# A change to a kernel

A Trainium2 kernel in raw Bass. Each change is traced through the code before it is run; then its result is given, and at the end why.

## The inputs

From the reference program:

~~~python
kernel_name = 'mk_xattn_ffn_d4_seqx_r4_d018c2'
~~~

The reference program's inputs, by name, type and shape:

~~~text
x: float32 [8, 256, 256]
ctx_1024: float32 [8, 256, 256]
mask_BxS2_bk0: bool [8, 256]
mask_Bx1xSxS2_bf0: bool [8, 1, 256, 256]
L0_xattn_Wk: float32 [256, 256]
L0_xattn_Wq: float32 [256, 256]
L0_xattn_Wv: float32 [256, 256]
L0_xattn_Wo: float32 [256, 256]
L0_ffn_gate_w: float32 [256, 8]
L0_ffn_w1: float32 [8, 256, 1024]
L0_ffn_b1: float32 [8, 1024]
L0_ffn_w2: float32 [8, 1024, 256]
L0_ffn_b2: float32 [8, 256]
L1_xattn_ln_x_w: float32 [256]
L1_xattn_ln_x_b: float32 [256]
L1_xattn_ln_l_w: float32 [256]
L1_xattn_ln_l_b: float32 [256]
L1_xattn_Wq: float32 [256, 512]
L1_xattn_Wkv: float32 [256, 1024]
L1_xattn_q_scale: float32 [64]
L1_xattn_k_scale: float32 [64]
L1_xattn_Wo: float32 [512, 256]
L1_xattn_ln_o_w: float32 [256]
L1_xattn_ln_o_b: float32 [256]
L1_ffn_W_in: float32 [256, 1024]
L1_ffn_b_in: float32 [1024]
L1_ffn_W_out: float32 [1024, 256]
L1_ffn_b_out: float32 [256]
L2_xattn_ln_media_w: float32 [256]
L2_xattn_ln_media_b: float32 [256]
L2_xattn_ln_lat_w: float32 [256]
L2_xattn_ln_lat_b: float32 [256]
L2_xattn_Wq: float32 [256, 512]
L2_xattn_Wk: float32 [256, 512]
L2_xattn_Wv: float32 [256, 512]
L2_xattn_Wout: float32 [512, 256]
L2_ffn_Wg: float32 [256, 8]
L2_ffn_bg: float32 [8]
L2_ffn_W1: float32 [8, 256, 512]
L2_ffn_b1: float32 [8, 512]
L2_ffn_W2: float32 [8, 512, 256]
L2_ffn_b2: float32 [8, 256]
L3_xattn_wq_w: float32 [256, 256]
L3_xattn_wq_b: float32 [256]
L3_xattn_wk_w: float32 [256, 256]
L3_xattn_wk_b: float32 [256]
L3_xattn_wv_w: float32 [256, 256]
L3_xattn_wv_b: float32 [256]
L3_xattn_wo_w: float32 [256, 256]
L3_xattn_wo_b: float32 [256]
L3_xattn_ln_g: float32 [256]
L3_xattn_ln_b: float32 [256]
L3_ffn_w1: float32 [1024, 256]
L3_ffn_b1: float32 [1024]
L3_ffn_w2: float32 [256, 1024]
L3_ffn_b2: float32 [256]
~~~

## The kernel

This version passes the check below. Parts that the changes do not touch are left out, as marked.

~~~python
import numpy as np
import concourse.bass as bass
import concourse.mybir as mybir
from contextlib import ExitStack
ACT = mybir.ActivationFunctionType
ALU = mybir.AluOpType
AX = mybir.AxisListType
F32 = mybir.dt.float32
F32R = mybir.dt.float32r
BF16 = mybir.dt.bfloat16
U8 = mybir.dt.uint8
I32 = mybir.dt.int32
# ... lines 13 to 23 left out
def _lay_rows():
    o = 0
    for name, n in (("low", 256), ("lob", 256), ("bout", 256), ("bk", 256), ("bv", 256), ("bo", 256),
                    ("lng", 256), ("lnb", 256), ("fb1", 1024), ("fb2", 256), ("bg", 8)):
# ... lines 28 to 33 left out
    def __init__(self, sem, step=1, base=0):
        self.sem, self.step, self.base = sem, step, base
    def after(self, n):
        return Flag(self.sem, self.step, self.base + n * self.step)
class Seat:
    def __init__(self, e, sem):
        self.e, self.sem, self.n, self.met = e, sem, 0, {}
    def wait_ge(self, flag, n):
        value = flag.base + n * flag.step
        if n > 0 and self.met.get(id(flag.sem), 0) < value:
            self.e.wait_ge(flag.sem, value)
            self.met[id(flag.sem)] = value
# ... lines 46 to 49 left out
    def settle(self, n=None):
        n = self.n if n is None else n
# ... lines 52 to 54 left out
    def chain(self, ins):
        self.mark(ins)
        self.settle()
# ... lines 58 to 61 left out
    def bank(self, k):
        return self.banks[self.at[k] % len(self.banks)]
# ... lines 64 to 66 left out
def region(base, own=F32):
    state = [0]
    def take(words, dt=own, **dims):
# ... lines 70 to 72 left out
        if dt is not own:
# ... lines 74 to 84 left out
class Core:
    def __init__(self, nc, io, out, ctx):
# ... lines 87 to 90 left out
        self.stat_of = {}
        sb = self.sb
        self.X = sb("X", [128, 16, 256])
# ... lines 94 to 108 left out
        self.st = sb("st", [128, 8, 6])
        self.mv = sb("mv", [128, 16, 2])
        self.mv2 = sb("mv2", [128, 16, 2])
        self.cmv = sb("cmv", [128, 16, 2])
        self.crs = sb("crs", [128, 16])
        self.rs = sb("rs", [128, 16])
# ... lines 115 to 123 left out
    def arena(self, name, words, dt=F32):
        if self.scope is None:
# ... lines 126 to 130 left out
    def flag(self, name, events=0, step=1):
        if name not in self.flags:
            self.flags[name] = Flag(self.ctx.enter_context(self.nc.semaphore(name)), step)
            self.used[name] = 0
        f = self.flags[name].after(self.used[name])
        self.used[name] += events
        return f
# ... lines 138 to 140 left out
        o, _ = COLS[name]
        return self.cols[:, o + j:o + j + 1]
    def row(self, name):
        o, n = ROWS[name]
        return self.rows[:, o:o + n]
    def bank(self, i):
        return self.banks[i][:, :]
    def stats(self, v, dst, src, t, flag=None):
        v.chain(v.e.bn_stats(self.st[:, t % 8, :], src))
        ins = v.e.bn_aggr(dst, self.st[:, t % 8, :])
        if flag is not None:
            ins.then_inc(flag.sem, 1)
    def rstd(self, g, dst, var, n, flag, eps=1e-5, op=ALU.add):
        g.chain(g.e.tensor_scalar(dst, var, eps, None, op))
        g.e.tensor_tensor(dst, dst, self.nhalf[:, 0:n], ALU.pow).then_inc(flag.sem, 1)
    def residual(self, v, t, src, heir, flag=None):
        if flag is None:
            v.chain(v.e.tensor_tensor(self.X[:, t, :], src, self.X[:, t, :], ALU.add))
        else:
            v.e.tensor_tensor(self.X[:, t, :], src, self.X[:, t, :], ALU.add).then_inc(flag[0].sem, 1)
            v.wait_ge(*flag)
        if heir:
            self.stats(v, self.mv[:, t, :], self.X[:, t, :], t, self.stat_of[heir] if t % 4 == 3 else None)
class Fence:
    def __init__(self, k, own=("pe", "dv", "ac", "po")):
# ... lines 166 to 175 left out
class Norm:
    def __init__(self, k, tag, slots, affine=None, twice=False, fresh=False, hook=None):
# ... lines 178 to 180 left out
        self.rsd = k.flag("n_rs", 4)
        self.tok = k.flag("n_tok", 4)
        self.tr = k.flag("n_tr", 8)
        self.ha = k.flag("n_ha", 4)
        self.hd = k.flag("n_hd", 4)
        k.stat_of[tag] = self.stat
# ... lines 187 to 193 left out
    def pe(self, t, behind=None):
        k = self.k
        for g in range(4):
# ... lines 197 to 199 left out
            for c in range(2):
                b = k.banks[(2 * g + c) % 4]
                if g >= 2:
                    t.wait_ge(self.ha if c == 0 else self.hd, g - 1)
                for j in range(4):
                    ins = t.e.transpose(b[:, j * 128:(j + 1) * 128], self.keep(4 * g + j)[:, c * 128:(c + 1) * 128], k.ident[:, :])
                ins.then_inc(self.tr.sem, 1)
            if behind and g:
                behind(g - 1)
        if behind:
            behind(3)
    def dv(self, v, amid=None):
        k = self.k
        for what, g in self.order():
# ... lines 214 to 216 left out
            elif what == "stat" and self.fresh:
                v.wait_ge(k.setup.x[g], 1)
                for t in T:
                    ins = v.e.bn_stats(k.st[:, t % 8, :], k.X[:, t, :])
                v.chain(ins)
                for t in T:
                    ins = v.e.bn_aggr(k.mv[:, t, :], k.st[:, t % 8, :])
                ins.then_inc(self.stat.sem, 1)
                k.setup.group_dv(v, g)
            elif what == "norm":
                v.wait_ge(self.rsd, g + 1)
                if 4 * g >= len(self.slots):
                    v.wait_ge(self.tr, 2 * (g - len(self.slots) // 4) + 2)
                    if self.hook:
                        v.settle()
                for t in T:
                    ins = v.e.tensor_scalar(self.keep(t), k.X[:, t, :], k.mv[:, t, 0:1], k.rs[:, t:t + 1], ALU.subtract, ALU.mult)
                ins.then_inc(self.tok.sem, 1)
                if amid and g == 0:
                    amid()
            elif what == "turn":
                if self.hook:
                    v.wait_ge(self.tok, g + 1)
                    for t in T:
                        self.hook(v, t, self.keep(t))
                v.wait_ge(self.tr, 2 * g + 2)
                o, i = k.HT[:, 1, g * 512:(g + 1) * 512], k.bank((2 * g + 1) % 4)
                if self.affine:
                    w, b = self.affine
                    ins = v.e.tensor_scalar(o, i, k.col(w, 1), k.col(b, 1), ALU.mult, ALU.add)
# ... lines 247 to 255 stand in the diff
            o, i = k.HT[:, 0, g * 512:(g + 1) * 512], k.bank((2 * g) % 4)
            if self.affine:
                w, b = self.affine
                ins = a.e.activation(o, i, ACT.Identity, scale=k.col(w, 0), bias=k.col(b, 0))
# ... lines 260 to 268 stand in the diff
                g.chain(g.e.tensor_scalar(dst, var, 1.0 + eps, eps * eps, ALU.mult, ALU.add))
# ... lines 270 to 275 stand in the diff
class Setup:
    def __init__(self, k):
        self.k = k
        self.idn, self.cst, self.causal = k.dma("b2", 1), k.dma("cst", 4), k.dma("mk", 1)
        self.x, self.ctx = [k.dma(f"gather{i}", 1) for i in range(4)], [k.dma(f"gather{i}", 1) for i in range(4, 8)]
        self.w0, self.rows, self.gates = k.dma("w0", 4), k.dma("rows", 1), k.dma("gw", 2)
        self.z0, self.z2 = k.dma("z0", 3), k.dma("z2", 5)
        self.made = k.flag("made", 1)
        self.tr, self.ca, self.cd = k.flag("ctx_tr", 8), k.flag("ctx_a", 4), k.flag("ctx_d", 4)
        self.cst_ = k.flag("ctx_stat", 1)
        self.crs = k.flag("ctx_rs", 1)
        self.ctx0 = k.WB[:, 0:4096].rearrange("p (t d) -> p t d", t=16)
# ... lines 288 to 291 left out
    def sp(self, s):
# ... lines 293 to 295 left out
        for g in range(4):
            s.e.dma_start(k.X[:, 4 * g:4 * g + 4, :], x[:, 4 * g:4 * g + 4, :]).then_inc(self.x[g].sem, 16)
# ... lines 298 to 303 left out
        s.e.dma_start(k.rows[:, :], io["rows"].to_broadcast([128, NROW])).then_inc(self.rows.sem, 16)
# ... lines 305 to 308 left out
        for name, blank, flag in (("sorted_h0", "blank0", self.z0), ("sorted_h2", "blank2", self.z2)):
# ... lines 310 to 313 left out
    def po(self, g):
        g.wait_ge(self.made, 1)
# ... lines 316 to 324 left out
    def group_dv(self, v, g):
        v.wait_ge(self.tr, 2 * g + 2)
        v.e.tensor_copy(self.k.ctxT[:, 1, g * 512:(g + 1) * 512], self.k.bank(4 + (2 * g + 1) % 4)).then_inc(self.cd.sem, 1)
    def stats_dv(self, v, i):
        k, T = self.k, (2 * i, 2 * i + 1)
        if i < 8:
            for t in T:
                ins = v.e.bn_stats(k.st[:, t % 8, :], self.ctx0[:, t, :])
            v.chain(ins)
            for t in T:
                ins = v.e.bn_aggr(k.cmv[:, t, :], k.st[:, t % 8, :])
# ... lines 336 to 344 left out
    def ac(self, a):
        c = self.k.io["ctx"].rearrange("(t p) d -> p t d", p=128)
        for g in range(4):
            a.e.dma_start(self.ctx0[:, 4 * g:4 * g + 4, :], c[:, 4 * g:4 * g + 4, :]).then_inc(self.ctx[g].sem, 16)
    def group_ac(self, a, g):
        a.wait_ge(self.tr, 2 * g + 1)
# ... lines 351 to 353 left out
    def group_pe(self, t, g):
        k = self.k
        t.wait_ge(self.ctx[g], 1)
        for c in range(2):
# ... lines 358 to 362 left out
            ins.then_inc(self.tr.sem, 1)
    def between(self, g):
        return (0, 1, 2) if g == 0 else (3,) if g == 1 else ()
class Layer0Attention:
    QUADS = 32
    def __init__(self, k):
# ... lines 369 to 373 left out
        self.norm = Norm(k, "l0", tiles(rb(2048, t=8, d=256)), fresh=True)
# ... lines 375 to 379 left out
        self.O = [rb(1024, q=4, n=256) for _ in range(2)]
# ... lines 381 to 388 left out
        self.opd, self.ores = f("outp", 8), f("res", 8)
# ... lines 390 to 409 left out
    def free(self, t, key):
        was = self.T.before(key)
        if was is None:
# ... lines 413 to 436 left out
    def pe_piece(self, t, kind, b, j):
        k, u = self.k, self.k.setup
        bk = k.bank(self.T.bank((kind, b, j)))
# ... lines 440 to 456 left out
        elif kind == "ot":
            t.wait_ge(self.oev, 2 * b + 2)
            for q in range(4):
                ins = t.e.transpose(bk[:, q * 128:(q + 1) * 128], self.O[b % 2][:, q, j * 128:(j + 1) * 128], k.ident[:, :])
# ... lines 461 to 505 left out
        b, c, o, _ = self.heads(n)
# ... lines 507 to 516 left out
    def values(self, t, n):
        b, _, _, heads = self.heads(n)
# ... lines 519 to 523 left out
        O = self.k.bank(4)
        for j in range(2):
            for x, h in enumerate(heads):
                ins = t.e.matmul(O[32 * x:32 * x + 32, n % 2 * 256:n % 2 * 256 + 256], self.V[b % 2][:, j, h, :],
# ... lines 528 to 534 left out
        bk = k.bank(self.T.bank((kind, b, j)))
# ... lines 536 to 549 left out
    def ac(self, a):
        k = self.k
        self.norm.ac(a)
        a.wait_ge(k.setup.cst, 4)
        for p in self.first:
            self.ac_piece(a, *p)
        for n, (mid, end) in enumerate(self.steps):
            for x in range(4):
                if n < self.QUADS:
                    u = 4 * n + x
                    P, m = self.P[u % 8], 2 * (u % 8)
                    a.wait_ge(self.maxed, u + 1)
                    for h in range(2):
                        ins = a.e.activation(P[:, h * 256:(h + 1) * 256], P[:, h * 256:(h + 1) * 256], ACT.Exp, scale=-1.0,
                                             bias=self.mx[:, m + h:m + h + 1])
                    ins.then_inc(self.exped.sem, 1)
                if x == 2:
                    for p in mid:
                        self.ac_piece(a, *p)
                for y in {1: (0, 1), 3: (3,)}.get(x, ()):
                    u = 4 * (n - 1) + y
                    if 0 <= u < 4 * self.QUADS:
                        self.turn_out(a, u)
                        a.e.activation(self.PT[y], k.bank(self.T.bank(("unit", u, 0))), ACT.Copy).then_inc(self.pt.sem, 1)
            for p in end:
                self.ac_piece(a, *p)
            if n >= 3 and n % 2:
                b, h = divmod((n - 3) // 2, 2)
                a.wait_ge(self.pved, n - 1)
                a.wait_ge(self.ott, 2 * (b - 1))
                a.e.activation(self.O[b % 2][:, 2 * h:2 * h + 2, :], k.bank(4).rearrange("p (q n) -> p q n", q=2), ACT.Copy).then_inc(self.oev.sem, 1)
        for p in self.last:
            self.ac_piece(a, *p)
    def dv_piece(self, v, kind, b, j):
        k = self.k
        bk = k.bank(self.T.bank((kind, b, j)))
# ... lines 586 to 593 left out
        elif kind == "ot":
# ... lines 595 to 599 left out
            v.e.tensor_tensor(self.On[:, j, :].rearrange("p (n d) -> p n d", d=16), o[:, :, 0:16],
                              rc.rearrange("p (n o) -> p n o", o=1).to_broadcast([128, 16, 16]), ALU.mult).then_inc(self.onrm.sem, 1)
        elif kind == "out":
            v.wait_ge(self.opd, b + 1)
            k.residual(v, 2 * b, bk[:, 0:256], "e0")
            k.residual(v, 2 * b + 1, bk[:, 256:512], "e0", (self.ores, b + 1))
# ... lines 606 to 639 left out
    def po(self, g):
        self.norm.po(g)
        self.k.setup.factors(g)
    def sp(self, s):
        pass
class Experts:
    SHIFTED, SELECTED, PLACED, KNOWN, GATED = 1, 2, 3, 4, 5
    def __init__(self, k, tag, heir, ff, topk, nt, temp, bias, nwb):
        self.k, self.tag, self.heir, self.ff, self.topk, self.nt, self.temp, self.bias, self.nwb = \
            k, tag, heir, ff, topk, nt, temp, bias, nwb
# ... lines 650 to 654 left out
        self.Hn = A[:, 10752:14880].rearrange("p (t d) -> p t d", t=16)
        self.norm = Norm(k, tag, tiles(self.Hn[:, :, 0:256]))
# ... lines 657 to 674 left out
        self.ys, self.first_gelu = [r(256) for _ in range(3)], r(1)
# ... lines 676 to 696 left out
    def pe(self, t):
# ... lines 698 to 702 left out
        bk, n = k.bank(7), self.n
# ... lines 704 to 714 left out
        for i in range(self.nt):
# ... lines 716 to 721 left out
            if self.biased(i) is not None:
# ... lines 723 to 731 left out
        k, bk = self.k, self.k.bank(7)
# ... lines 733 to 739 left out
    def turn_pe(self, t, i):
# ... lines 741 to 745 left out
        if self.biased(i) is not None:
# ... lines 747 to 767 left out
    def ac(self, a):
        k, nf, nq = self.k, self.nf, self.nq
        self.fence.pass_(a, "ac")
        self.norm.ac(a)
        a.wait_ge(self.routing, self.SHIFTED)
        a.e.activation(self.E, self.E, ACT.Exp).then_inc(self.exped.sem, 1)
        a.e.activation(self.first_gelu, k.nhalf[:, 0:1], ACT.Gelu)
        for i in range(self.nt):
            w, g = self.w[i % self.nwb], self.gb[i % 2]
            a.wait_ge(self.dn, i - 1)
            for q in range(nq):
                at = i * nq + q
                a.wait_ge(self.up_q, at + 1)
                for j in range(4):
                    ft = 4 * q + j
                    a.e.activation(g[:, ft, :], k.bank(at % 4)[:, j * 128:(j + 1) * 128], ACT.Gelu,
                                   bias=w[:, 4 * self.ff + ft:4 * self.ff + ft + 1]).then_inc(self.gel.sem, 1)
    def over(self, x):
        return x.rearrange("p (t o) -> p t o", o=1).to_broadcast([128, 16, 8])
    def select(self, v):
        k, e, L, E, M, S = self.k, v.e, self.L, self.E, self.M, self.S
        topk, m1, bc = self.topk, self.m1, self.over
        revb = k.rev[:, :].rearrange("p (o e) -> p o e", o=1).to_broadcast([128, 16, 8])
        v.wait_ge(self.logits, 1)
        lg = k.bank(7)[:, 0:128].rearrange("p (t e) -> p t e", e=8)
        if self.bias is not None:
            v.chain(e.tensor_tensor(L, lg, self.bias.rearrange("p (o e) -> p o e", o=1).to_broadcast([128, 16, 8]), ALU.add))
# ... lines 795 to 797 left out
        v.chain(e.tensor_reduce(m1, L, AX.X, ALU.max))
        e.tensor_tensor(E, L, bc(m1), ALU.subtract).then_inc(self.routing.sem, 1)
        for c in range(topk):
            if c:
                v.chain(e.tensor_scalar(S[:, 0, :, :], M[:, c - 1, :, :], -3.0e38, None, ALU.mult))
                v.chain(e.tensor_tensor(L, L, S[:, 0, :, :], ALU.add))
                v.chain(e.tensor_reduce(m1, L, AX.X, ALU.max))
            v.chain(e.tensor_tensor(M[:, c, :, :], L, bc(m1), ALU.is_equal))
            v.chain(e.tensor_tensor(M[:, c, :, :], M[:, c, :, :], revb, ALU.mult))
            v.chain(e.tensor_reduce(m1, M[:, c, :, :], AX.X, ALU.max))
            v.chain(e.tensor_tensor(M[:, c, :, :], M[:, c, :, :], bc(m1), ALU.is_equal))
    def worth(self, v):
# ... lines 810 to 812 left out
        v.chain(e.tensor_reduce(d, E, AX.X, ALU.add))
        v.chain(e.reciprocal(d, d))
        v.chain(e.tensor_tensor(E, E, bc(d), ALU.mult))
        for c in range(topk):
            v.chain(e.tensor_tensor(S[:, c, :, :], E, M[:, c, :, :], ALU.mult))
            v.chain(e.tensor_reduce(gv[:, c, :], S[:, c, :, :], AX.X, ALU.add))
# ... lines 819 to 828 left out
    def route(self, v):
# ... lines 830 to 833 left out
        bk = k.bank(7)
# ... lines 835 to 844 left out
        v.chain(e.tensor_tensor(exc, inc, tot, ALU.subtract))
        v.chain(e.tensor_tensor(exc, exc, pre, ALU.add))
        v.chain(e.tensor_scalar(nb[0], inc[:, n - 1, :], 63.5, 1.0 / 128, ALU.add, ALU.mult))
        v.chain(e.tensor_scalar(nb[0], nb[0], MAGIC, MAGIC, ALU.add, ALU.subtract))
# ... lines 849 to 856 left out
        v.chain(e.tensor_tensor(nb[0], T, nb[0], ALU.subtract))
        v.chain(e.tensor_scalar(nb[0], nb[0], 128.0, None, ALU.mult))
        v.chain(e.tensor_tensor(exc, exc, nb[0].rearrange("p (o e) -> p o e", o=1).to_broadcast([128, n, 8]), ALU.add))
        v.chain(e.tensor_tensor(exc, exc, Mf, ALU.mult))
        v.chain(e.tensor_reduce(self.posf, exc, AX.X, ALU.add))
        e.tensor_copy(self.pos, self.posf).then_inc(self.routing.sem, 1)
        v.chain(e.tensor_tensor(self.cmpb[0:1, :, :], T[0:1, :].rearrange("p (o e) -> p o e", o=1).to_broadcast([1, nt, 8]),
                                k.iota[0:1, 0:nt].rearrange("p (i o) -> p i o", o=1).to_broadcast([1, nt, 8]), ALU.is_le))
        v.chain(e.tensor_reduce(self.exf[0:1, :], self.cmpb[0:1, :, :], AX.X, ALU.add))
        e.tensor_scalar(self.ex[0:1, :], self.exf[0:1, :], 7.0, None, ALU.min).then_inc(self.routing.sem, 1)
    def dv(self, v):
# ... lines 868 to 880 left out
        for i in range(nt):
# ... lines 882 to 887 left out
            v.e.tensor_copy(self.ys[i % 3], k.bank(4 + i % 2)[:, 0:256]).then_inc(self.yc.sem, 1)
            for other in self.beside:
                other.step_dv(v, i)
    def finish(self, v, g):
# ... lines 892 to 903 left out
        ins.then_inc(k.stat_of[self.heir].sem, 1)
# ... lines 905 to 914 left out
    def po(self, g):
        k, n = self.k, self.n
        self.fence.pass_(g, "po")
        self.norm.po(g)
        g.wait_ge(self.routing, self.PLACED)
        g.wait_ge(*self.cleared)
        g.wait_ge(self.norm.tok, 4)
        for c in range(self.topk):
            g.wait_ge(self.sc, 16 * c)
            g.chain(g.e.tensor_copy(self.Hn[:, :, 256:258].bitcast(I32),
                                    k.ids[:, c, :].rearrange("p (t o) -> p t o", o=1).to_broadcast([128, 16, 2])))
            for t in range(16):
                g.e.indirect_dma_start(out=self.h, out_offset=bass.IndirectOffsetOnAxis(ap=self.pos[:, c * 16 + t:c * 16 + t + 1], axis=0),
                                       in_=self.Hn[:, t, :], in_offset=None).then_inc(self.sc.sem, 16)
        for i in range(self.nt):
            g.wait_ge(self.yc, i + 1)
            g.e.indirect_dma_start(out=self.y, out_offset=bass.IndirectOffsetOnAxis(ap=self.place[:, i:i + 1], axis=0),
                                   in_=self.ys[i % 3], in_offset=None).then_inc(self.ay[i % 3].sem, 16)
# ... lines 933 to 966 left out
class Perceiver:
    N = 128
    def __init__(self, k, which, heir, affine_x, affine_z):
        self.k, self.which, self.heir, self.affine_x = k, which, heir, affine_x
# ... lines 971 to 973 left out
        self.norm = Norm(k, f"p{which}", tiles(keep.rearrange("p (t d) -> p t d", t=8)), affine_z, twice=True)
# ... lines 975 to 998 left out
        if which == 1:
            self.sq, self.ssd, self.rn, self.nrm, self.zt = (f(n, 48) for n in ("p_sq", "p_ss", "p_rn", "p_nrm", "ztr"))
            self.ost, self.orn, self.oy, self.oa = f("ost", 8), f("orn", 8), f("oy", 8), f("oa", 8)
# ... lines 1002 to 1048 left out
    def free_m(self, t, key):
        was = self.M.before(key)
        if was is None:
# ... lines 1052 to 1061 left out
    def free_z(self, seat, key):
        was = self.Z.before(key)
        if was is None:
# ... lines 1065 to 1070 left out
    def rows_of(self, seat, b, j):
        k = self.k
        if j == 0:
            seat.wait_ge(self.cxe, b + 1)
            return self.xT[b % 2]
        self.norm.ready(seat, 2 * b)
        return k.HT[:, :, b * 256:b * 256 + 256]
    def pe_piece(self, t, kind, g, j, s):
# ... lines 1079 to 1099 left out
        elif s == 0:
# ... lines 1101 to 1106 left out
            x = self.rows_of(t, b, half)
# ... lines 1108 to 1118 left out
        elif s == 3:
            z, T, e = self.kn[self.Z.bank(key)], k.bank(5), 3 * g + j
            was = self.U.before(key)
            if was is not None:
# ... lines 1123 to 1177 left out
    def ac_piece(self, a, kind, g, j, s):
        k, key = self.k, (kind, g, j)
        if kind == "context":
            if s == 2:
                w, bias = self.affine_x
# ... lines 1183 to 1187 left out
                for c in range(2):
                    ins = a.e.activation(self.xT[g % 2][:, c, :], bk[:, c * 256:(c + 1) * 256], ACT.Identity,
                                         scale=k.col(w, c), bias=k.col(bias, c))
# ... lines 1191 to 1210 left out
    def ac(self, a):
        k = self.k
        self.fence.pass_(a, "ac")
        for p in self.early:
            self.ac_piece(a, *p)
        self.norm.ac(a)
        for p in self.first:
            self.ac_piece(a, *p)
        for i in range(0, self.N + 4, 2):
            for x in range(2):
                if i < self.N:
                    m = (i + x) % 4
                    P = self.P[m]
                    a.wait_ge(self.maxed, i + x + 1)
                    if self.which == 1:
                        ins = a.e.activation(P, P, ACT.Exp, scale=-1.0, bias=self.mx[:, m:m + 1], accum_out=self.sm[:, m:m + 1])
                    else:
                        a.wait_ge(self.turned, i + x - 3)
                        ins = a.e.activation(P, k.bank(x), ACT.Exp, bias=self.mx[:, m:m + 1], accum_out=self.sm[:, m:m + 1])
                    ins.then_inc(self.exped.sem, 1)
            for x in range(2):
                for at in (i + x, i + x + 0.5):
                    for p in self.pieces(at):
                        self.ac_piece(a, *p)
                u = i - 2 + x
                if 0 <= u < self.N:
                    _, _, h, o = self.of_unit(u)
                    a.wait_ge(self.turned, u + 1)
                    a.wait_ge(self.pved, u // 4 - 1)
                    a.e.activation(self.PT[u // 4 % 2][o][:, :, h * 128:(h + 1) * 128], k.bank(2 + u % 2).rearrange("p (k n) -> p k n", k=4),
                                   ACT.Copy).then_inc(self.pt.sem, 1)
            if i % 8 == 2 and 0 <= i - 10 < self.N:
                b, hg = divmod((i - 10) // 8, 2)
                a.wait_ge(self.pved, (i - 10) // 4 + 2)
                a.wait_ge(self.opm, b)
                a.e.activation(self.OT[:, 2 * hg:2 * hg + 2, :], k.bank(4).rearrange("p (c n) -> p c n", c=2), ACT.Copy).then_inc(self.oev.sem, 1)
    def dv_piece(self, v, kind, g, j, s):
        k, key = self.k, (kind, g, j)
        if kind == "context":
            if s == 0:
                v.wait_ge(self.ax, g + 1)
                v.wait_ge(k.setup.crs, 1)
                for i in range(2):
                    t = 2 * g + i
                    ins = v.e.tensor_scalar(self.xn[:, i, :], self.xn[:, i, :], k.cmv[:, t, 0:1], k.crs[:, t:t + 1], ALU.subtract, ALU.mult)
                ins.then_inc(self.cxn.sem, 1)
        elif kind == "out":
            if self.which == 2:
                if s == 2:
                    bk = k.bank(self.M.bank(key))
                    v.wait_ge(self.opm, g + 1)
                    k.residual(v, 2 * g, bk[:, 0:256], self.heir)
                    k.residual(v, 2 * g + 1, bk[:, 256:512], self.heir, (self.opx, g + 1))
                return
            bk = k.bank(self.M.bank(key))
            if s == 2:
                v.wait_ge(self.opm, g + 1)
                k.stats(v, k.mv2[:, 2 * g, :], bk[:, 0:256], 0)
                k.stats(v, k.mv2[:, 2 * g + 1, :], bk[:, 256:512], 1, self.ost)
            elif s == 3:
                y = self.kn[self.Z.bank(key)]
                v.wait_ge(self.ost, g + 1)
                v.wait_ge(self.orn, g + 1)
                self.free_z(v, key)
                for i in range(2):
                    t = 2 * g + i
                    ins = v.e.tensor_scalar(y[:, i * 256:(i + 1) * 256], bk[:, i * 256:(i + 1) * 256], k.mv2[:, t, 0:1], k.rs[:, t:t + 1],
                                            ALU.subtract, ALU.mult)
                ins.then_inc(self.oy.sem, 1)
            elif s == 5:
                y = self.kn[self.Z.bank(key)]
                v.wait_ge(self.oa, g + 1)
                k.residual(v, 2 * g, y[:, 0:256], self.heir)
                k.residual(v, 2 * g + 1, y[:, 256:512], self.heir, (self.opx, g + 1))
        elif j < 3:
            e = 3 * g + j
            if self.which == 1 and s == 1:
                v.wait_ge(self.sq, e + 1)
                v.wait_ge(self.nrm, e - 2)
                v.e.tensor_reduce(self.ss[e % 3], self.kn[self.Z.bank(key)].rearrange("p (h d) -> p h d", h=8), AX.X, ALU.add).then_inc(self.ssd.sem, 1)
            elif self.which == 1 and s == 2:
# ... lines 1292 to 1294 left out
                v.e.tensor_tensor(z, k.bank(self.M.bank(key)).rearrange("p (h d) -> p h d", h=8),
                                  self.ss[e % 3].rearrange("p (h o) -> p h o", o=1).to_broadcast([128, 8, 64]), ALU.mult).then_inc(self.nrm.sem, 1)
# ... lines 1297 to 1338 left out
    def largest(self, v, u):
# ... lines 1340 to 1347 left out
        else:
            v.wait_ge(self.exped, u - 3)
            v.e.tensor_reduce(self.mx[:, m:m + 1], k.bank(u % 2), AX.X, ALU.max, negate=True).then_inc(self.maxed.sem, 1)
    def po_piece(self, q, kind, g, j, s):
# ... lines 1352 to 1359 left out
        elif kind == "out" and s == 2:
            q.wait_ge(self.ost, g + 1)
            k.rstd(q, k.rs[:, 2 * g:2 * g + 2], k.mv2[:, 2 * g:2 * g + 2, 1], 2, self.orn)
        elif kind == "out" and s == 4:
            y = self.kn[self.Z.bank((kind, g, j))]
            q.wait_ge(self.oy, g + 1)
            for i in range(2):
                v = y[:, i * 256:(i + 1) * 256]
                q.chain(q.e.tensor_tensor(v, v, k.row("low"), ALU.mult))
                ins = q.e.tensor_tensor(v, v, k.row("lob"), ALU.add)
# ... lines 1370 to 1372 left out
    def mask(self, q, b):
# ... lines 1374 to 1376 left out
        q.e.tensor_scalar(self.mb[b % 2][:, 0:256], self.mk[:, b * 256:(b + 1) * 256], 1.0, BIG, ALU.subtract, ALU.mult).then_inc(self.masked.sem, 1)
    def po(self, q):
        self.fence.pass_(q, "po")
        if self.which == 1:
            q.wait_ge(self.k.setup.rows, 1)
            for b in range(2):
                ins = q.e.memset(self.mb[b][:, 256:512], 0.0)
            ins.then_inc(self.mzero.sem, 1)
            self.mask(q, 0)
        self.norm.po(q)
        if self.which == 1:
            for p in self.first:
                self.po_piece(q, *p)
            for i in range(2 * self.N + 8):
                for p in self.pieces(i / 2):
                    self.po_piece(q, *p)
            for p in self.last:
                self.po_piece(q, *p)
# ... lines 1395 to 1397 left out
    def sp_first(self, s):
        self.fence.meet(s, "sp")
        self.load_context(s, 0)
        if self.which == 1:
            s.e.dma_start(self.mk, self.k.io["mask1"].to_broadcast([128, 2048])).then_inc(self.a_mk.sem, 16)
# ... lines 1403 to 1422 left out
class Layer1Ffn(Beside):
    def __init__(self, k, heir):
        self.k, self.heir = k, heir
# ... lines 1426 to 1428 left out
        self.norm = Norm(k, "f1", tiles(r(2048, t=8, d=256)), hook=self.absmax)
# ... lines 1430 to 1441 left out
        self.dn, self.res = f("down", 16), f("res", 16)
# ... lines 1443 to 1446 left out
    def absmax(self, v, t, s):
        v.mark(v.e.tensor_reduce(self.am[:, t:t + 1], s, AX.X, ALU.max, apply_absolute_value=True))
    def pe(self, t):
# ... lines 1450 to 1474 left out
        for n in range(4):
            for j in range(4):
                i = 4 * n + j
                bk = k.bank(4 + i % 3)
                t.wait_ge(self.res, i - 2)
# ... lines 1480 to 1490 left out
    def spread_dv(self, v, dst, src, nth):
        b = self.k.bank(7)
        v.settle()
        v.e.tensor_reduce(dst, src, AX.X, ALU.max).then_inc(self.amax.sem, 1)
        v.wait_ge(self.amt, 2 * nth - 1)
        v.e.tensor_reduce(dst[0:1, :], b[0:1, 0:128], AX.X, ALU.max).then_inc(self.amr.sem, 1)
# ... lines 1497 to 1499 left out
    def step_dv(self, v, i):
        e, aw, sw, iw = v.e, self.aw, self.sw, self.iw
        if i in (0, 1):
            v.wait_ge(*self.ready_w)
            v.mark(e.tensor_reduce(aw[:, 8 * i:8 * i + 8], (self.WI, self.WO)[i], AX.X, ALU.max, apply_absolute_value=True))
# ... lines 1505 to 1510 left out
        elif 3 <= i < 19:
# ... lines 1512 to 1515 left out
            if c < 8:
                ins = e.tensor_scalar(w, w, MAGIC, None, ALU.subtract)
            else:
                ins = e.tensor_scalar(w, w, MAGIC, iw[:, c:c + 1], ALU.subtract, ALU.mult)
            if i == 18:
                ins.then_inc(self.wdone.sem, 1)
    def parts(self, v, n):
        u, hi, lo = self.xr[n % 2], self.XP[:, :, n, 0, :], self.XP[:, :, n, 1, :]
        v.chain(v.e.tensor_scalar(hi, u, MAGIC, None, ALU.subtract))
        v.e.scalar_tensor_tensor(out=lo, in0=u, scalar=MAGIC, in1=hi, op0=ALU.subtract, op1=ALU.subtract).then_inc(self.hq.sem, 1)
    def rounded(self, v, i):
        h = self.hid[i // 4][:, i % 4 * 2:i % 4 * 2 + 2, :]
        v.wait_ge(self.hrd, i + 1)
        v.e.tensor_scalar(h, h, MAGIC, self.sc[:, 5:6], ALU.subtract, ALU.mult).then_inc(self.hidq.sem, 1)
    def dv(self, v):
# ... lines 1531 to 1538 left out
        v.wait_ge(self.norm.ha, 4)
# ... lines 1540 to 1542 left out
        for n in range(4):
            for f in range(8):
# ... lines 1545 to 1548 left out
                ins = e.tensor_reduce(self.gm[:, 8 * n + f:8 * n + f + 1], self.hid[n][:, f, :], AX.X, ALU.max, apply_absolute_value=True)
# ... lines 1550 to 1557 left out
        for n in range(4):
            for j in range(4):
# ... lines 1560 to 1562 left out
                v.chain(e.tensor_tensor(k.X[:, t, :], k.X[:, t, :], k.row("bout"), ALU.add))
                v.wait_ge(self.dn, t + 1)
                k.residual(v, t, k.bank(4 + t % 3)[:, 0:256], self.heir, (self.res, t + 1))
    def ac(self, a):
        k = self.k
        self.fence.pass_(a, "ac")
        for n in range(4):
            c, q = divmod(n, 2)
            a.wait_ge(self.wturn, n + 1)
            a.e.activation(self.W1[:, c, q * 512:(q + 1) * 512], k.bank(4 + n % 2), ACT.Copy).then_inc(self.wev.sem, 1)
        self.norm.ac(a)
        a.wait_ge(self.amb, 2)
        a.wait_ge(self.norm.ha, 4)
        a.wait_ge(self.norm.hd, 4)
        for n in range(4):
            if n < 3:
                a.wait_ge(self.hq, n)
                a.e.activation(self.xr[(n + 1) % 2], k.HT[:, :, (n + 1) * 512:(n + 2) * 512], ACT.Copy,
                               scale=self.sc[:, 1:2], bias=MAGIC).then_inc(self.xrd.sem, 1)
            for f in range(8):
                at = 8 * n + f
                a.wait_ge(self.up, at + 1)
                a.e.activation(self.hid[n][:, f, :], k.bank(at % 4), ACT.Gelu, scale=self.iw[:, f:f + 1],
                               bias=k.col("bin", f)).then_inc(self.gel.sem, 1)
        a.wait_ge(self.amb, 4)
        for i in range(16):
            h = self.hid[i // 4][:, i % 4 * 2:i % 4 * 2 + 2, :]
            a.e.activation(h, h, ACT.Copy, scale=self.sc[:, 4:5], bias=MAGIC).then_inc(self.hrd.sem, 1)
    def po(self, g):
        self.fence.pass_(g, "po")
        self.norm.po(g)
class Layer3Attention(Beside):
    def __init__(self, k, heir):
        self.k, self.heir = k, heir
        r = region(k.arena("x3a", 14336))
        self.Hn = r(4096, t=16, d=256)
        self.norm = Norm(k, "x3", tiles(self.Hn))
        self.a_m = k.dma("mask0", 1)
        self.pen = k.small[:, 0:16]
# ... lines 1602 to 1608 stand in the diff
        self.am, self.ad, self.cm, self.ca = f("x3_am", 8), f("x3_ad", 8), f("x3_cm", 8), f("x3_ca", 8)
        self.om, self.od, self.st, self.rn = f("outp", 8), f("x3_od", 8), f("ost", 8), f("orn", 8)
        self.yn, self.ya, self.res = f("oy", 8), f("oa", 8), f("res", 8)
        self.penned = f("x3_pen", 1)
        self.fence = Fence(k)
        walk = []
        for i in range(10):
            for what, b in (("Q", i), ("C", i - 1), ("O", i - 2)):
                if 0 <= b < 8:
                    walk.append((what, b))
        self.R = Turns((4, 5, 6, 7, 0, 1, 2, 3), walk)
        k.leave()
# ... lines 1621 to 1626 left out
    def free(self, t, key):
        was = self.R.before(key)
        if was is not None:
            what, b = was
            t.wait_ge({"Q": self.qb, "C": self.ca, "O": self.od}[what], b + 1)
# ... lines 1632 to 1634 left out
        for h, w, flag, was in ((0, self.wk, self.km, self.kb), (1, self.wv, self.vm, self.vb)):
# ... lines 1636 to 1661 left out
    def keys_dv(self, v, b):
        k = self.k
        for h, dst, bias, done, flag in ((0, self.Ks, "bk", self.km, self.kb), (1, self.Vs, "bv", self.vm, self.vb)):
# ... lines 1665 to 1667 left out
            v.e.tensor_tensor(dst[b % 2], bk.rearrange("p (a n) -> p a n", a=2),
                              k.row(bias).rearrange("p (o n) -> p o n", o=1).to_broadcast([128, 2, 256]), ALU.add).then_inc(flag.sem, 1)
# ... lines 1670 to 1672 left out
    def amid_dv(self, v, n):
        k, b = self.k, n
        if b < 8:
            v.wait_ge(self.am, b + 1)
            v.e.tensor_tensor(self.As[b].rearrange("p (c n) -> p c n", c=2), k.bank(6)[:, 0:256].rearrange("p (c n) -> p c n", c=2),
                              k.blk[:, :].rearrange("p (o n) -> p o n", o=1).to_broadcast([128, 2, 128]), ALU.mult).then_inc(self.ad.sem, 1)
        if b + 2 < 8:
            self.keys_dv(v, b + 2)
    def step_dv(self, v, i):
        if i == 0:
            v.wait_ge(self.a_m, 1)
            v.mark(v.e.tensor_reduce(self.pen, self.mk, AX.X, ALU.max))
        elif i == 1:
            v.settle()
            v.e.tensor_scalar(self.pen, self.pen, -3.0e38, 3.0e38, ALU.mult, ALU.mult).then_inc(self.penned.sem, 1)
    def pe(self, t):
# ... lines 1689 to 1692 left out
        for i in range(10):
            if i == 2:
                self.norm.ready(t, 15)
            if i < 8:
                lo = i * 256
                bk = k.bank(self.R.bank(("Q", i)))
# ... lines 1699 to 1706 left out
            if 0 <= b < 8:
                bk = k.bank(self.R.bank(("C", b)))
# ... lines 1709 to 1713 left out
                                     start=True, stop=True)
                ins.then_inc(self.cm.sem, 1)
            b = i - 2
            if 0 <= b < 8:
                bk = k.bank(self.R.bank(("O", b)))
                self.free(t, ("O", b))
                t.wait_ge(self.ca, b + 1)
                for a in range(2):
                    for c in range(2):
                        ins = t.e.matmul(bk[:, a * 256:(a + 1) * 256], self.Cs[b % 2][:, c, a * 128:(a + 1) * 128], self.wo[:, c, :],
                                         start=c == 0, stop=c == 1)
                ins.then_inc(self.om.sem, 1)
# ... lines 1726 to 1732 stand in the diff
                a.wait_ge(self.qm, i + 1)
                a.wait_ge(self.cm, i - 2)
                for c in range(2):
                    ins = a.e.activation(self.Qs[i % 3][:, c, :], bk[:, c * 256:(c + 1) * 256], ACT.Identity, bias=k.col("bq", c))
                ins.then_inc(self.qb.sem, 1)
            b = i - 1
            if 0 <= b < 8:
                a.wait_ge(self.cm, b + 1)
                a.wait_ge(self.om, b - 1)
                a.e.activation(self.Cs[b % 2], k.bank(self.R.bank(("C", b))).rearrange("p (c n) -> p c n", c=2), ACT.Copy).then_inc(self.ca.sem, 1)
    def dv(self, v):
        k = self.k
        self.fence.pass_(v, "dv")
        self.norm.dv(v)
# ... lines 1747 to 1791 stand in the diff
                k.rstd(g, k.rs[:, 2 * i:2 * i + 2], k.mv2[:, 2 * i:2 * i + 2, 1], 2, self.rn)
            b = i - 1
# ... lines 1794 to 1805 stand in the diff
    SEGS = 25
    def __init__(self, k):
        self.k = k
        r = region(k.arena("f3a", 10240))
        rb = region(k.WB)
        wq = region(k.WA[:, 6144:8192])
        self.wq = [wq(1024, dt=BF16, k=2, n=1024), wq(1024, dt=BF16, k=8, n=256)]
        self.sc = k.small[:, 560:568]
        self.hs = [rb(1024) for _ in range(4)]
        self.scr = [[rb(256) for _ in range(2)], [rb(1024) for _ in range(2)]]
        self.hb = [r(512, dt=BF16) for _ in range(3)]
        self.hT = [r(512, dt=BF16, k=8, n=128) for _ in range(3)]
# ... lines 1818 to 1820 left out
        self.ys = [r(256) for _ in range(3)]
        self.stt = k.small[:, 128:384].rearrange("p (t s) -> p t s", t=16)
        k.stat_of["f3"] = self.stat = k.flag("n_stat", 4)
        self.rn = k.flag("n_rs", 4)
# ... lines 1825 to 1829 left out
        q = ("sqr", "top", "rsd", "cut", "mul", "inv", "rnd", "out", "tr", "ev")
        self.q = [{a: f(f"f3_{a}{j}", n) for a in q} for j in range(2)]
        self.dn, self.yd, self.res = f("down", n), f("y", n), f("f3_res", n)
# ... lines 1833 to 1860 left out
    def step_dv(self, v, i):
        e, sc = v.e, self.sc
        if i in (2, 3):
            v.wait_ge(*self.ready_w)
            j = i - 2
            e.tensor_reduce(sc[:, 4 * j:4 * j + 1], self.w[j].rearrange("p k n -> p (k n)"), AX.X, ALU.add,
# ... lines 1867 to 1871 left out
        elif 8 <= i < 14:
# ... lines 1873 to 1877 left out
            elif s == 1:
                v.mark(e.tensor_scalar(w, w, MAGIC, 1.0, ALU.subtract, ALU.min))
            else:
                e.tensor_scalar(self.wq[j], w, -1.0, None, ALU.max).then_inc(self.wready.sem, 1)
    def pe(self, t):
        k = self.k
        self.fence.pass_(t, "pe")
        for i, s in self.walk():
            if s in (8, 20):
                j = 0 if s == 8 else 1
                d = (self.xb, self.hb)[j][i % 3]
                T = k.bank(self.T.bank((i, j))).bitcast(BF16)
                was = self.T.before((i, j))
                if was is not None:
# ... lines 1892 to 1895 left out
                ins.then_inc(self.q[j]["tr"].sem, 1)
# ... lines 1897 to 1913 left out
    def ac(self, a):
        k = self.k
        self.fence.pass_(a, "ac")
        for i, s in self.walk():
            j = 0 if s < 11 else 1
            q, c = self.q[j], self.stt[:, i, 8 * j:8 * j + 4]
            src = self.xs[i % 4] if j == 0 else self.hs[i % 4]
            if s in (1, 13):
                a.wait_ge(self.xn if j == 0 else self.gel, i + 1)
                a.wait_ge(q["sqr"], i - 1)
                a.e.activation(self.scr[j][i % 2], src, ACT.Square, accum_out=c[:, 0:1]).then_inc(q["sqr"].sem, 1)
            elif s in (3, 15):
                a.wait_ge(q["rsd"], i + 1)
                a.wait_ge(q["top"], i + 1)
                a.e.activation(src, src, ACT.Copy, scale=c[:, 0:1]).then_inc(q["mul"].sem, 1)
            elif s in (7, 19):
                a.wait_ge(q["rnd"], i + 1)
                a.wait_ge(q["tr"], i - 2)
                a.e.activation((self.xb, self.hb)[j][i % 3], src, ACT.Copy, bias=-MAGIC).then_inc(q["out"].sem, 1)
            elif s in (9, 21):
                T = k.bank(self.T.bank((i, j))).bitcast(BF16)
                a.wait_ge(q["tr"], i + 1)
                a.wait_ge(self.up if j == 0 else self.dn, i - 2)
                if j == 0:
                    ins = a.e.activation(self.xT[i % 3], T[:, 0:256].rearrange("p (k n) -> p k n", k=2), ACT.Copy)
                else:
                    ins = a.e.activation(self.hT[i % 3], T.rearrange("p (k n) -> p k n", k=8), ACT.Copy)
                ins.then_inc(q["ev"].sem, 1)
            elif s == 12:
                a.wait_ge(self.hd, i + 1)
                h = self.hs[i % 4]
                a.e.activation(h, h, ACT.Gelu).then_inc(self.gel.sem, 1)
    def dv(self, v):
        k, e, sc = self.k, v.e, self.sc
        self.fence.pass_(v, "dv")
        for i, s in self.walk():
# ... lines 1950 to 1952 left out
            if s == 0:
                v.wait_ge(self.rn, i // 4 + 1)
                v.wait_ge(self.q[0]["out"], i - 3)
                e.tensor_scalar(src, k.X[:, i, :], k.mv[:, i, 0:1], k.rs[:, i:i + 1], ALU.subtract, ALU.mult).then_inc(self.xn.sem, 1)
            elif s in (1, 13):
                v.wait_ge(self.xn if j == 0 else self.gel, i + 1)
                e.tensor_reduce(c[:, 1:2], src, AX.X, ALU.max, apply_absolute_value=True).then_inc(q["top"].sem, 1)
# ... lines 1960 to 1962 left out
                e.tensor_scalar(c[:, 1:2], c[:, 1:2], c[:, 0:1], 1e-5, ALU.mult, ALU.max).then_inc(q["cut"].sem, 1)
# ... lines 1964 to 1975 left out
            elif s == 11:
# ... lines 1977 to 1979 left out
                for x in range(2):
                    ins = e.scalar_tensor_tensor(out=h[:, x * 512:(x + 1) * 512], in0=k.bank((2 * i + x) % 4), scalar=scale,
                                                 in1=k.row("fb1")[:, x * 512:(x + 1) * 512], op0=ALU.mult, op1=ALU.add)
                ins.then_inc(self.hd.sem, 1)
            elif s == 23:
                v.wait_ge(self.dn, i + 1)
                v.wait_ge(self.res, i - 2)
                e.scalar_tensor_tensor(out=self.ys[i % 3], in0=k.bank(6 + i % 2)[:, 0:256], scalar=self.stt[:, i, 11:12], in1=k.row("fb2"),
                                       op0=ALU.mult, op1=ALU.add).then_inc(self.yd.sem, 1)
    def po(self, g):
        k = self.k
        self.fence.pass_(g, "po")
        for i in range(4):
            g.wait_ge(self.stat, i + 1)
            k.rstd(g, k.rs[:, 4 * i:4 * i + 4], k.mv[:, 4 * i:4 * i + 4, 1], 4, self.rn)
        for i, s in self.walk():
            j = 0 if s < 11 else 1
            q, c = self.q[j], self.stt[:, i, 8 * j:8 * j + 4]
            if s in (2, 14):
                g.wait_ge(q["sqr"], i + 1)
                g.chain(g.e.tensor_scalar(c[:, 0:1], c[:, 0:1], 1.0 / (1024 if j else 256), 1e-5, ALU.mult, ALU.add))
                g.e.tensor_tensor(c[:, 0:1], c[:, 0:1], k.nhalf[:, 0:1], ALU.pow).then_inc(q["rsd"].sem, 1)
            elif s == 24:
                g.wait_ge(self.yd, i + 1)
                g.e.tensor_tensor(k.X[:, i, :], k.X[:, i, :], self.ys[i % 3], ALU.add).then_inc(self.res.sem, 1)
    def sp(self, s):
# ... lines 2006 to 2008 left out
        for g in range(4):
            s.wait_ge(self.res, 4 * g + 4)
            s.e.dma_start(ov[:, 4 * g:4 * g + 4, :], k.X[:, 4 * g:4 * g + 4, :]).then_inc(s_out.sem, 16)
# ... lines 2012 to 2014 left out
        self.k, self.base, self.after, self.loads = k, region(base), after, []
    def place(self, name, parts):
        flag = self.k.dma(name, len(parts))
# ... lines 2018 to 2024 left out
        for view, src, flag in self.loads:
            s.e.dma_start(view, src).then_inc(flag.sem, 16)
def build(nc, io, out):
    ctx = ExitStack()
    with ctx:
# ... lines 2030 to 2036 left out
        e2 = Experts(k, "e2", "x3", 512, 2, 39, 5.0, k.row("bg"), 4)
# ... lines 2038 to 2057 left out
        p1.norm.source, x3.norm.source = e0.finish, e2.finish
# ... lines 2059 to 2064 left out
        own = {n: ctx.enter_context(nc.semaphore("own_" + n)) for n in ("pe", "dv", "ac", "po", "sp")}
# ... lines 2066 to 2076 left out
        def _(eng):
            seat = Seat(eng, own["ac"])
            for stage in stages:
                stage.ac(seat)
        @block.gpsimd
        def _(eng):
            seat = Seat(eng, own["po"])
            for stage in stages:
                stage.po(seat)
# ... lines 2086 to 2155 left out
~~~

## The check

Each version is built for the chip and then run in the instruction-level simulator with its race detector on. The run must end, and the outputs must be finite and agree with the reference within bounds. A version can fail by a data race, a semaphore race, a deadlock, NaN or inf, wrong values, a read of memory that it has not written, or a refusal by the build. The simulator fills memory that was never written with NaN and refuses most reads of bytes that still belong to an earlier tile. The race detector takes semaphore waits and drains, with what follows from them, as order. Queue order serves between TensorE's matmuls and transposes, except in the row-tile case below; on another engine it does not order a compute instruction's write after an earlier compute instruction's read, whatever the distance. It also counts as data races, when nothing orders them, two engines on one PSUM bank and 32-partition quadrant, reads included; two matmuls from different row tiles of one tiling mode into one bank and quadrant; and two Pool instructions in which different Q7 cores both read or both write the same 16 partitions, the cores being counted from each operand's start partition. A wait on an engine's compute instruction covers its earlier compute instructions. Most reads of SBUF or PSUM bytes last written under another tensor's name are refused, padding included.

## Change 1, to the kernel above

~~~diff
--- before.py
+++ after.py
@@ -247,9 +247,11 @@
                 else:
                     ins = v.e.tensor_copy(o, i)
                 ins.then_inc(self.hd.sem, 1)
-    def ac(self, a):
+    def ac(self, a, behind=None):
         k = self.k
         for g in range(4):
+            if behind and g:
+                behind(g - 1)
             for c in k.setup.between(g) if self.fresh else ():
                 k.setup.group_ac(a, c)
             a.wait_ge(self.tr, 2 * g + 1)
@@ -260,9 +262,13 @@
             else:
                 ins = a.e.activation(o, i, ACT.Copy)
             ins.then_inc(self.ha.sem, 1)
-    def po(self, g):
+        if behind:
+            behind(3)
+    def po(self, g, behind=None):
         k, eps = self.k, 1e-5
         for j in range(4):
+            if behind and j >= 2:
+                behind(j - 2)
             dst, var = k.rs[:, 4 * j:4 * j + 4], k.mv[:, 4 * j:4 * j + 4, 1]
             g.wait_ge(self.stat, j + 1)
             if self.twice:
@@ -270,6 +276,9 @@
             else:
                 g.chain(g.e.tensor_scalar(dst, var, eps, None, ALU.add))
             g.e.tensor_tensor(dst, dst, k.nhalf[:, 0:4], ALU.pow).then_inc(self.rsd.sem, 1)
+        if behind:
+            behind(2)
+            behind(3)
     def ready(self, seat, t):
         seat.wait_ge(self.ha, t // 4 + 1)
         seat.wait_ge(self.hd, t // 4 + 1)
@@ -1602,7 +1611,8 @@
         self.Cs = [r(512, a=2, n=256) for _ in range(2)]
         self.Qs = [r(512, a=2, n=256) for _ in range(3)]
         self.As = [k.ctxT[:, 0, b * 256:(b + 1) * 256] for b in range(8)]
-        self.ys = [r(256) for _ in range(6)]
+        self.ys = [r(512, a=2, d=256) for _ in range(3)]
+        self.ha, self.hb = k.flag("n_ha", 4), k.flag("n_rs", 4)
         f = k.flag
         self.km, self.vm, self.qm = f("keys", 8), f("x3_vm", 8), f("queries", 8)
         self.kb, self.vb, self.qb = f("x3_kb", 8), f("x3_vb", 8), f("x3_qb", 8)
@@ -1726,7 +1736,7 @@
     def ac(self, a):
         k = self.k
         self.fence.pass_(a, "ac")
-        self.norm.ac(a)
+        self.norm.ac(a, lambda j: self.penalty(a, j))
         for i in range(9):
             if i < 8:
                 bk = k.bank(self.R.bank(("Q", i)))
@@ -1747,45 +1757,55 @@
         for i in range(10):
             b = i
             if b < 8:
-                bk, y = k.bank(self.R.bank(("O", b))), self.rows_of(b)
+                bk, y = k.bank(self.R.bank(("O", b))), self.ys[b % 3]
                 v.wait_ge(self.om, b + 1)
-                v.wait_ge(self.penned, 1)
+                v.wait_ge(self.hb, b // 2 + 1)
                 v.wait_ge(self.res, b - 2)
-                for a in range(2):
-                    ins = v.e.tensor_tensor(y[a], bk[:, a * 256:(a + 1) * 256], k.row("bo"), ALU.add)
-                ins.then_inc(self.od.sem, 1)
+                v.e.tensor_tensor(y, bk.rearrange("p (a n) -> p a n", a=2), self.Hn[:, 2 * b:2 * b + 2, :], ALU.add).then_inc(self.od.sem, 1)
                 v.wait_ge(self.od, b + 1)
                 for a in range(2):
-                    t = 2 * b + a
-                    ins = v.e.scalar_tensor_tensor(out=y[a], in0=self.Hn[:, t, :], scalar=self.pen[:, t:t + 1], in1=y[a], op0=ALU.add, op1=ALU.add)
-                v.chain(ins)
-                for a in range(2):
-                    ins = v.e.bn_stats(k.st[:, (2 * b + 2 + a) % 8, :], y[a])
+                    ins = v.e.bn_stats(k.st[:, (2 * b + 2 + a) % 8, :], y[:, a, :])
                 v.chain(ins)
                 for a in range(2):
                     ins = v.e.bn_aggr(k.mv2[:, 2 * b + a, :], k.st[:, (2 * b + 2 + a) % 8, :])
                 ins.then_inc(self.st.sem, 1)
             b = i - 1
             if 0 <= b < 8:
-                y = self.rows_of(b)
+                y = self.ys[b % 3]
                 v.wait_ge(self.st, b + 1)
                 v.wait_ge(self.rn, b + 1)
                 for a in range(2):
                     t = 2 * b + a
-                    ins = v.e.tensor_scalar(y[a], y[a], k.mv2[:, t, 0:1], k.rs[:, t:t + 1], ALU.subtract, ALU.mult)
+                    ins = v.e.tensor_scalar(y[:, a, :], y[:, a, :], k.mv2[:, t, 0:1], k.rs[:, t:t + 1], ALU.subtract, ALU.mult)
                 ins.then_inc(self.yn.sem, 1)
             b = i - 2
             if 0 <= b < 8:
-                y = self.rows_of(b)
+                x = k.X[:, 2 * b:2 * b + 2, :]
                 v.wait_ge(self.ya, b + 1)
-                k.residual(v, 2 * b, y[0], self.heir)
-                k.residual(v, 2 * b + 1, y[1], self.heir, (self.res, b + 1))
-    def rows_of(self, b):
-        return [self.ys[2 * b % 6 + a] for a in range(2)]
+                v.e.tensor_tensor(x, self.ys[b % 3], x, ALU.add).then_inc(self.res.sem, 1)
+                v.wait_ge(self.res, b + 1)
+                for a in range(2):
+                    ins = v.e.bn_stats(k.st[:, (2 * b + a) % 8, :], x[:, a, :])
+                v.chain(ins)
+                for a in range(2):
+                    ins = v.e.bn_aggr(k.mv[:, 2 * b + a, :], k.st[:, (2 * b + a) % 8, :])
+                if b % 2:
+                    ins.then_inc(k.stat_of[self.heir].sem, 1)
+    def added(self, g, j):
+        k = self.k
+        h = self.Hn[:, 4 * j:4 * j + 4, :]
+        g.wait_ge(self.ha, j + 1)
+        g.e.tensor_tensor(h, h, k.row("bo").rearrange("p (o n) -> p o n", o=1).to_broadcast([128, 4, 256]), ALU.add).then_inc(self.hb.sem, 1)
+    def penalty(self, a, j):
+        a.wait_ge(self.norm.tr, 2 * j + 2)
+        a.wait_ge(self.penned, 1)
+        for t in range(4 * j, 4 * j + 4):
+            ins = a.e.activation(self.Hn[:, t, :], self.Hn[:, t, :], ACT.Identity, bias=self.pen[:, t:t + 1])
+        ins.then_inc(self.ha.sem, 1)
     def po(self, g):
         k = self.k
         self.fence.pass_(g, "po")
-        self.norm.po(g)
+        self.norm.po(g, lambda j: self.added(g, j))
         for i in range(9):
             if i < 8:
                 g.wait_ge(self.st, i + 1)
@@ -1794,12 +1814,10 @@
             if b < 0:
                 continue
             g.wait_ge(self.yn, b + 1)
-            for y in self.rows_of(b):
-                g.chain(g.e.tensor_tensor(y, y, k.row("lng"), ALU.mult))
-                ins = g.e.tensor_tensor(y, y, k.row("lnb"), ALU.add)
-                if y is self.rows_of(b)[0]:
-                    g.chain(ins)
-            ins.then_inc(self.ya.sem, 1)
+            y = self.ys[b % 3]
+            w, s = (k.row(n).rearrange("p (o n) -> p o n", o=1).to_broadcast([128, 2, 256]) for n in ("lng", "lnb"))
+            g.chain(g.e.tensor_tensor(y, y, w, ALU.mult))
+            g.e.tensor_tensor(y, y, s, ALU.add).then_inc(self.ya.sem, 1)
     def ahead_sp(self, s):
         s.e.dma_start(self.mk, self.k.io["mask0"].rearrange("(t p) n -> p t n", p=128)).then_inc(self.a_m.sem, 16)
 class Layer3Ffn(Beside):
~~~

### Trace

**1. Hunks in order.**
- `Norm.ac` takes `behind`. It calls `behind(g - 1)` at the top of trips 1 to 3 and `behind(3)` at the end.
- `Norm.po` takes `behind`. It calls `behind(j - 2)` at the top of trips j = 2 and 3, then `behind(2)` and `behind(3)` at the end.
- `Layer3Attention.__init__`: `ys` goes from six 256-word tiles to three 512-word tiles. New flags are `self.ha, self.hb = k.flag("n_ha", 4), k.flag("n_rs", 4)`.
- `Layer3Attention.ac` passes `penalty` to `norm.ac`.
- `Layer3Attention.dv`: the row-bias add and penalty leave the loop. `Hn` is added to bank O in one instruction, the `penned` wait becomes an `hb` wait, and the residual and its statistics are written out over two tiles.
- New `added` (Pool, `Hn` += bo) and `penalty` (ScalarE, `Hn` += pen).
- `Layer3Attention.po` passes `added` to `norm.po`. The lng/lnb pair becomes one multiply and one add over 512 columns.

**2. Space.** `ys` was 6 × 256 = 1536 words and is now 3 × 512 = 1536 words. The arena does not grow.

**3. Operands.** `penalty` is a ScalarE Identity with a [128,1] bias on SBUF tiles. `added` is a Pool `tensor_tensor` on SBUF only. The new `od` instruction is VectorE with one PSUM input (the bank) and one SBUF input, and one PSUM tensor input is allowed. All are legal.

**4. Is `Hn` free when `penalty` writes it?** TensorE reads `Hn` in the transposes. `penalty(0)` waits `self.norm.tr, 2`, which covers both column halves of group 0. VectorE wrote those tiles before `tok`, and the transposes come after them. `added(0)` waits on `self.ha`, and the loop waits on `hb`. The intended chain is sound if those flags count what they name.

**5. What do the new flags count?** `flag` returns `self.flags[name].after(self.used[name])` and then adds `events` to `used`. A wait targets `flag.base + n * flag.step`. In `Norm.__init__`, `self.rsd = k.flag("n_rs", 4)` and `self.ha = k.flag("n_ha", 4)`. The x3 Norm is built before the new line. With A the base of `norm.ha` and B the base of `norm.rsd`:
- `self.ha` has base A+4 on the same semaphore `n_ha`.
- `self.hb` has base B+4 on the same semaphore `n_rs`.

The numbering therefore assumes that all four norm increments precede all four new ones. Both callbacks are interleaved, so this has to be run by hand.

**6. ScalarE order on `n_ha`.**
- g = 0: waits tr 1, evacuates, A+1.
- g = 1: `penalty(0)`, A+2; then evacuation 1 after tr 3, A+3.
- g = 2: `penalty(1)` after tr 4, A+4; then evacuation 2 after `a.wait_ge(self.tr, 5)`, A+5.
- g = 3: `penalty(2)`, A+6; evacuation 3, A+7. End: `penalty(3)`, A+8.

**7. Pool order on `n_rs`.**
- j = 0: rstd of group 0, B+1.
- j = 1: rstd of group 1, B+2.
- j = 2: `behind(0)` runs first. This is `added(0)`, with `g.wait_ge(self.ha, 1)`, whose value is A+4+1 = A+5.
- Only after that come the `stat` 3 wait, the rstd of group 2 and its `rsd` increment.

**8. Can A+5 arrive while Pool stands there?** By step 6 the fifth increment of `n_ha` is evacuation 2, which waits `norm.tr` ≥ 5. The fifth `tr` increment comes from the first column half of TensorE's group 2, which transposes `self.keep(8)` to `self.keep(11)`. VectorE writes those tiles in the "norm" piece for g = 2, behind `v.wait_ge(self.rsd, 3)`, value B+3. `n_rs` stands at B+2, and Pool is the engine that raises it: its next increment, from `added(0)`, lies behind the wait for A+5. The cycle is:
- Pool waits for `n_ha` A+5 (ScalarE);
- ScalarE waits for `tr` 5 (TensorE);
- TensorE needs `tok` 3 (VectorE);
- VectorE waits for `n_rs` B+3 (Pool).

**9. Does a hidden line break or carry the cycle?** The TensorE wait at the head of a group is in lines 197 to 199, left out. The printed code gives `self.tok` four events, incremented after each group of tiles. Transposing group 2 without it would read tiles not yet written, so the group must follow `tok` 3. `order()` is also left out, but in any order the g = 2 "norm" piece requires `rsd` 3. Could another stage raise either semaphore? Each engine's block runs its stages in sequence, and ScalarE and Pool are both inside x3, so nothing later can add. Earlier stages' increments are already within A and B.

**10. Does anything fail before the stop?** At that point ScalarE has run at most `penalty(0)` and `penalty(1)`. `penned` comes from `step_dv` at i = 1, beside the e2 loop, ahead of x3's norm. TensorE's group 2 waits `ha` 1 = A+1, a true evacuation. The false targets, such as `norm.ha` 2 = A+2 being met by `penalty(0)`, are first used by TensorE's group 3, past the stop. VectorE's `rsd` 1 and 2 are genuine. `n_ha` is raised by ScalarE alone and `n_rs` by Pool alone, so no competing increments show up before then.

**11. Remaining places.** The `ys` slot b % 3 is guarded by `self.res, b - 2`: at b = 3 it needs 1, the residual of block 0. Pool's 512-column multiply is chained before its add, and both use the same partitions. Statistics slots: the main set uses (2b+2+a) % 8. The residual of block b−2 uses (2b−4+a) % 8, four further on in the ring, so within a trip they do not meet. The heir increment comes at odd b, four in all. None of these is reached before the stop.

**12. Weighing.** The shared numbering would also let `rsd` 3 be met by an `added` increment, which would be a stale read of `rs`. That increment can never occur, because Pool is already blocked by the same mistake. The cycle depends on no timing. The forecast is that the kernel stops in x3's norm, with Pool held at its first `added` wait.

Verdict before the run: it deadlocks (chance of passing: 3 in 100).

### Result

The version deadlocked.

~~~text
DeadlockException: Deadlock detected!
simulate(): machine quiescent with 40 timeline(s) still parked — deadlock:
  core 0 I-13454: parked on SemWait { wait: SyncWait { sync_type: semaphore, id: 123, ant_name: Some("n_rs"), wait_mode: sem_ge_imm, wait_value: Some(27), wait_reg: None }, receive_overhead_ns: 7 }
  core 0 I-17085: parked on SemWait { wait: SyncWait { sync_type: semaphore, id: 125, ant_name: Some("n_tr"), wait_mode: sem_ge_imm, wait_value: Some(53), wait_reg: None }, receive_overhead_ns: 8 }
[cut]
~~~

## Trying a fix

Steps 5 to 8 found it. With B = 24, the `n_rs` wait for 27 is VectorE's `rsd` 3; `n_tr` 53 is 48 + 5, evacuation 2. With the consecutive numbers that `flag` reserves, interleaved events need semaphores apart from `n_ha` and `n_rs`; `ctx_a` and `ctx_rs`, idle by x3, add none.

~~~diff
--- before.py
+++ after.py
@@ -1613,5 +1613,5 @@
         self.As = [k.ctxT[:, 0, b * 256:(b + 1) * 256] for b in range(8)]
         self.ys = [r(512, a=2, d=256) for _ in range(3)]
-        self.ha, self.hb = k.flag("n_ha", 4), k.flag("n_rs", 4)
+        self.ha, self.hb = k.flag("ctx_a", 4), k.flag("ctx_rs", 4)
         f = k.flag
         self.km, self.vm, self.qm = f("keys", 8), f("x3_vm", 8), f("queries", 8)
~~~

`added(0)` now waits only for `penalty(0)`, which needs `norm.tr` 2 and `penned`, so Pool reaches the third rstd. Norm flags again count only norm events. The semaphore total is unchanged. The risk is the left-out increments of `ctx_a` and `ctx_rs`: they are likely four from ScalarE and one from Pool, as declared, all finished before x3. A second fault hidden behind the stop, in the paired residual or statistics, seems less likely. Chance of passing: 86 in 100.

The patched version passed the check.

The run confirms that the third rstd is reached, and the check finds no second fault behind it; the patched version was not run on a chip. The patch cures the fault and gives up no part of the change or its overlap. That `ctx_a` and `ctx_rs` are "idle by x3", and raised as declared, was a guess at left-out lines that the pass supports but does not print. No printed line shows a second place to mend.

## Why change 1 failed

`flag` reserves numbers when the stage is built, and `value = flag.base + n * flag.step` holds only if the increments come in the reserved order. Before the change nothing else raised `n_ha` or `n_rs` between the norm's own four increments.

The cycle lies in the kernel's own waits and engine order, so a chip would hang too (not run); the Trainium skill's page "Debugging Trainium Hangs" lists unsatisfiable semaphore waits among the usual causes.

The trace in hindsight. The forecast before the run of change 1 was right, and steps 5 to 8 decided it. Step 11 is false in one place: "four further on in the ring". The main slots are 2b+2+a and the residual's 2b−4+a, which is 2b+4+a modulo 8, so two further on; within a trip they still do not meet. Step 9 inferred the left-out head of TensorE's group and held that the order in `order()` does not matter; the two printed waits fit its reading. The second fault of step 12, `rsd` 3 met by `added`, is absent from the patched version, where the callbacks do not raise the norm's semaphores.

To carry over. When a callback interleaved with a stage raises a counting semaphore that the stage also raises, write out the increments in engine order and compare them with the reserved bases. Numbers reserved as "after the norm" are wrong if the increments come during it.
